# A change to a kernel

A Trainium2 kernel in Tile for eight cores. Each change is traced through the code before it is run; then its result is given, and at the end why.

## The inputs

From the reference program:

~~~python
kernel_name = 'mk_decoder_postln_d1_seqx_r2_c605c0'
~~~

The reference program's inputs, by name, type and shape, before any split over the cores:

~~~text
x: bfloat16 [8, 512, 512]
ctx_1024: bfloat16 [8, 120, 512]
L0_attn_Wq: bfloat16 [512, 512]
L0_attn_Wk: bfloat16 [512, 512]
L0_attn_Wv: bfloat16 [512, 512]
L0_attn_Wo: bfloat16 [512, 512]
L0_attn_bo: bfloat16 [512]
L0_xattn_Wq: bfloat16 [512, 512]
L0_xattn_bq: bfloat16 [512]
L0_xattn_Wk: bfloat16 [512, 512]
L0_xattn_bk: bfloat16 [512]
L0_xattn_Wv: bfloat16 [512, 512]
L0_xattn_bv: bfloat16 [512]
L0_xattn_Wo: bfloat16 [512, 512]
L0_xattn_bo: bfloat16 [512]
L0_ffn_Wq: bfloat16 [512, 512]
L0_ffn_keys: bfloat16 [4, 128, 2, 64]
L0_ffn_down_embed: bfloat16 [8192, 512]
L0_ffn_up_embed: bfloat16 [8192, 512]
L0_ffn_Wg: bfloat16 [2048, 512]
L0_ffn_Wu: bfloat16 [2048, 512]
L0_ffn_Wd: bfloat16 [512, 2048]
~~~

## The kernel

This version passes the check below.

~~~python
import numpy as np
import ml_dtypes
import concourse.bass as bass
import concourse.tile as tile
from concourse import mybir
BF = mybir.dt.bfloat16
F32 = mybir.dt.float32
U32 = mybir.dt.uint32
ACT = mybir.ActivationFunctionType
ALU = mybir.AluOpType
AX = mybir.AxisListType
N_CORES = 8
EPS = 1e-5
NG = 8
PLAN = [((0, 6), (6, 10), (16, 26), (70, 30), (50, 40)), ((4, 10), (16, 22), (40, 40), (105, 30), (92, 40)),
        ((14, 18), (34, 28), (72, 40), (140, 30), (132, 38)), ((32, 24), (60, 36), (104, 40), (165, 20), (172, 38))]
def input_shard_spec():
    cores = ("core_a", "core_b", "hbm")
    spec = {"x": (cores, None, None), "ctx_1024": (cores, None, None), "L0_ffn_Wd": (None, cores)}
    for n in ("L0_attn_Wq", "L0_attn_Wk", "L0_attn_Wv", "L0_attn_Wo", "L0_xattn_Wq", "L0_xattn_Wk", "L0_xattn_Wv",
              "L0_xattn_Wo", "L0_ffn_Wq", "L0_ffn_Wg", "L0_ffn_Wu"):
        spec[n] = (cores, None) if n in ("L0_ffn_Wg", "L0_ffn_Wu") else (("core_a", "core_b"), "hbm")
    return spec
def _consts():
    bf = ml_dtypes.bfloat16
    p = np.arange(128)
    ident = np.eye(128, dtype=np.float32)
    rotT = np.zeros((128, 128), np.float32)
    for j in range(64):
        rotT[2 * j + 1, 2 * j] = -1.0
        rotT[2 * j, 2 * j + 1] = 1.0
    sel = np.zeros((128, 4, 128), np.float32)
    for g in range(4):
        for c in range(4):
            sel[32 * g + c, c, :] = 1.0
    keep = np.where(p[None, :] >= p[:, None], 3.0e38, 0.0).astype(np.float32)
    inv = 1.0 / 10000.0 ** (np.arange(0, 32, 2, dtype=np.float32) / 32.0)
    ang = np.arange(512, dtype=np.float32)[None, :] * inv[(p % 32) // 2][:, None]
    cs = np.cos(ang).astype(np.float32)
    sn = np.sin(ang).astype(np.float32)
    mneg = np.where(p[:, None] >= p[None, :], 0.0, -320000.0).astype(np.float32)
    io8 = np.tile(np.arange(8, dtype=np.float32)[None, :], (128, 1))
    cb = np.concatenate([ident, rotT, sel.reshape(128, 512), keep, cs, mneg], axis=1).astype(bf)
    cf = np.concatenate([sn, io8], axis=1).astype(np.float32)
    return cb, cf
def kernel(tc: tile.TileContext, ins: dict, outs: list) -> None:
    nc = tc.nc
    V, S, G, T = nc.vector, nc.scalar, nc.gpsimd, nc.tensor
    out = outs[0]
    x_d = ins["x"][0]
    ctx_d = ins["ctx_1024"][0]
    cb_np, cf_np = _consts()
    cb_d = nc.inline_tensor(cb_np, "const_b")
    cf_d = nc.inline_tensor(cf_np, "const_f")
    from contextlib import ExitStack
    es = ExitStack()
    with es:
        const = es.enter_context(tc.sbuf_pool(name="const", bufs=1))
        wpool = es.enter_context(tc.sbuf_pool(name="w", bufs=1))
        work = es.enter_context(tc.sbuf_pool(name="work", bufs=2))
        ps_s = es.enter_context(tc.psum_pool(name="ps_s", bufs=2))
        ps_q = es.enter_context(tc.psum_pool(name="ps_q", bufs=2))
        ps_c = es.enter_context(tc.psum_pool(name="ps_c", bufs=2))
        ps_m = es.enter_context(tc.psum_pool(name="ps_m", bufs=1))
        ps_y = es.enter_context(tc.psum_pool(name="ps_y", bufs=1))
        dram = es.enter_context(tc.tile_pool(name="dram", bufs=1, space=bass.MemoryType.DRAM))
        table = dram.tile([8192, 1024], BF, name="table")
        stage_cm = tc.sbuf_pool(name="stage", bufs=1)
        stage = stage_cm.__enter__()
        GROUP = [list(range(8))]
        idt = const.tile([128, 128], BF, name="idt")
        nc.sync.dma_start(out=idt[:], in_=cb_d[:, 0:128])
        n1 = stage.tile([128, 4, 256], BF, name="n3", bufs=2)
        for a, wn in enumerate(("L0_attn_Wq", "L0_attn_Wk", "L0_attn_Wv", "L0_attn_Wo")):
            (nc.scalar if a % 2 == 0 else nc.sync).dma_start(out=n1[:, a, :], in_=ins[wn][:, :])
        x_b = const.tile([128, 4, 512], BF, name="x_b")
        nc.scalar.dma_start(out=x_b[:], in_=x_d.rearrange("(c p) d -> p c d", p=128))
        cb = const.tile([128, 1536], BF, name="cb")
        nc.sync.dma_start(out=cb[:, 128:1536], in_=cb_d[:, 128:1536])
        cf = const.tile([128, 520], F32, name="cf")
        nc.scalar.dma_start(out=cf[:], in_=cf_d[:, :])
        ident = idt[:]
        rotT = cb[:, 128:256]
        sel = cb[:, 256:768].rearrange("p (c n) -> p c n", c=4)
        keep = cb[:, 768:896]
        cosT = cb[:, 896:1408]
        sinT = cf[:, 0:512]
        mneg = cb[:, 1408:1536]
        id4 = const.tile([128, 128, 4], BF, name="id4")
        V.tensor_copy(id4[:], ident.unsqueeze(2).to_broadcast([128, 128, 4]))
        ident4 = id4[:]
        io8 = cf[:, 512:520]
        evac_n = [0]
        def evac(dst, src, scale=None):
            evac_n[0] += 1
            if scale is not None:
                S.activation(dst, src, ACT.Copy, scale=scale)
            elif evac_n[0] % 2:
                S.copy(dst, src)
            else:
                V.tensor_copy(dst, src)
        def gather_all(dst, src):
            with tc.collective(replica_groups=GROUP, shared_outs=[dst], sems=1) as cc:
                (recv,) = cc.sems
                cc.remote_dma_broadcast_einops(dst, src, remote_sem=recv, repeat="R p f -> S p R f")
                cc.wait_inc(recv, 16, acquire=[dst])
        def transpose_into(dst, srcs):
            n = srcs[0].shape[0]
            pt = ps_c.tile([128, 4, 128], BF, name="C")
            for k, src in enumerate(srcs):
                T.transpose(pt[:, k, 0:n], src, ident[0:n, 0:n])
            return pt[:, 0:len(srcs), 0:n]
        E1h = []
        for a in range(2):
            m1 = stage.tile([128, 4, 128], BF, name="m1", bufs=2)
            evac(m1[:], transpose_into(None, [n1[:, 2 * a + b, k * 128:(k + 1) * 128] for b in range(2) for k in range(2)]))
            E1 = (stage, wpool)[a].tile([128, 8, 512], BF, name="E1%d" % a)
            gather_all(E1[:], m1[:].rearrange("p j o -> p (j o)"))
            E1h.append(E1[:].rearrange("p (c h) (w k o) -> p w h k c o", h=2, w=2, k=2))
        def lhs_w(E, w, c, k):
            return E[:, w, k // 2, k % 2, c, :]
        def rhs_w(E, w, k):
            return E[:, w, k // 2, k % 2]
        xT = stage.tile([128, 4, 512], BF, name="xT")
        for c in range(4):
            evac(xT[:, c, :], transpose_into(None, [x_b[:, t, c * 128:(c + 1) * 128] for t in range(4)]).rearrange("p a b -> p (a b)"))
        n2 = stage.tile([128, 5, 256], BF, name="n2")
        for a, wn in enumerate(("L0_xattn_Wk", "L0_xattn_Wv", "L0_xattn_Wq", "L0_xattn_Wo", "L0_ffn_Wq")):
            nc.sync.dma_start(out=n2[:, a, :], in_=ins[wn][:, :])
        m2 = stage.tile([128, 10, 128], BF, name="m2")
        for js in ((0, 1, 2, 3), (4, 5, 6, 7), (8, 9)):
            evac(m2[:, js[0]:js[-1] + 1, :], transpose_into(None, [n2[:, j // 2, (j % 2) * 128:(j % 2 + 1) * 128] for j in js]))
        E2 = wpool.tile([128, 8, 1280], BF, name="E2")
        gather_all(E2[:], m2[:].rearrange("p j o -> p (j o)"))
        E2v = E2[:].rearrange("p (c h) (w k o) -> p w h k c o", h=2, w=5, k=2)
        pid = nc.sync.partition_id()
        tview = table[:, :].rearrange("(r p a j) d -> a p r (j d)", r=8, p=128, a=4)
        for a in range(4):
            tp, tn, tb = ((work, "P", 2), (work, "P", 2), (work, "P2", 1), (work, "act", 1))[a]
            tt = tp.tile([128, 2048], BF, name=tn, bufs=tb)
            tt = tt[:].rearrange("p (j d) -> p j d", j=2)
            for j, wn in enumerate(("L0_ffn_down_embed", "L0_ffn_up_embed")):
                src = ins[wn][bass.ds(pid * 1024, 1024), :].rearrange("(p a j) d -> a p j d", p=128, a=4)[a]
                nc.sync.dma_start(out=tt[:, :, j * 512:(j + 1) * 512], in_=src)
            gather_all(tview[a], tt.rearrange("p j d -> p (j d)"))
        brow = const.tile([128, 512], BF, name="brow")
        for g, wn in enumerate(("L0_attn_bo", "L0_xattn_bo", "L0_xattn_bv", "L0_xattn_bq")):
            nc.scalar.dma_start(out=brow[32 * g:32 * g + 1, :], in_=ins[wn][:].unsqueeze(0))
        def ones(g, n=128):
            return sel[32 * g:32 * g + 1, 0, 0:n]
        bk = const.tile([128, 4], BF, name="bk")
        with nc.allow_non_contiguous_dma("small bias"):
            nc.scalar.dma_start(out=bk[:], in_=ins["L0_xattn_bk"][:].rearrange("(c p) -> p c", p=128))
        SC2 = float(32 ** -0.5)
        kT = const.tile([128, 4, 512], BF, name="kT")
        qT_all = const.tile([128, 4, 512], BF, name="qT_all")
        v_a = const.tile([128, 4, 16, 33], BF, name="v_a")
        G.memset(v_a[:], 1.0)
        m_bufs = []
        for n in range(5):
            mb = const.tile([128, 128], BF, name="m_sb%d" % n)
            G.memset(mb[:], 0.0)
            m_bufs.append(mb)
        def rsqrt(dst, var):
            ve = work.tile([128, 1], F32, name="ve")
            V.tensor_scalar(ve[:], var, EPS, None, ALU.add)
            yi = work.tile([128, 1], U32, name="yi")
            V.tensor_scalar(yi[:], ve[:].bitcast(U32), -0.5, 1597463007.0, ALU.mult, ALU.add)
            cur = yi[:].bitcast(F32)
            a = work.tile([128, 1], F32, name="nra")
            b = work.tile([128, 1], F32, name="nrb")
            for n in range(2):
                V.scalar_tensor_tensor(a[:], cur, ve[:], cur, ALU.mult, ALU.mult)
                V.tensor_scalar(b[:], a[:], -0.5, 1.5, ALU.mult, ALU.add)
                if n < 1:
                    nx = work.tile([128, 1], F32, name="nrc")
                    V.tensor_tensor(nx[:], cur, b[:], ALU.mult)
                    cur = nx[:]
                else:
                    V.tensor_tensor(dst, cur, b[:], ALU.mult)
        def layernorm_stats(y):
            st = work.tile([128, 6], F32, name="st")
            V.bn_stats(st[:], y)
            ag = work.tile([128, 2], F32, name="ag")
            V.bn_aggr(ag[:], st[:])
            rs = work.tile([128, 1], F32, name="rs")
            rsqrt(rs[:], ag[:, 1:2])
            nm = work.tile([128, 1], F32, name="nm")
            V.scalar_tensor_tensor(nm[:], ag[:, 0:1], -1.0, rs[:], ALU.mult, ALU.mult)
            return ag, rs, nm
        def max_transposed(m_sb, name, bufs, ps, pn):
            mp = ps.tile([128, 4, 128], BF, name=pn)
            T.transpose(mp[:, 0, :], m_sb[:], ident)
            mT = work.tile([128, 128], BF, name=name, bufs=bufs)
            V.tensor_copy(mT[:], mp[:, 0, :])
            return mT
        def normalize(ov, h0, o_sb):
            rc = work.tile([128, 8], F32, name="rc")
            V.reciprocal(rc[:], ov[:, :, 32])
            V.tensor_tensor(o_sb[:, h0 * 32:h0 * 32 + 256].rearrange("p (h e) -> p h e", h=8), ov[:, :, 0:32],
                            rc[:].unsqueeze(2).to_broadcast([128, 8, 32]), ALU.mult)
        def self_max(i):
            nk = (i + 1) * 128
            qT = qT_all[:, :, i * 128:(i + 1) * 128]
            m_v = m_bufs[i][:].rearrange("p (g c) -> p g c", g=4)
            for c in range(4):
                for g2 in range(2):
                    sp = [ps_q.tile([128, 512], F32, name="Q") for j in range(2)]
                    for j in range(2):
                        g = 2 * g2 + j
                        T.matmul(sp[j][:, 0:nk], lhsT=qT[32 * g:32 * g + 32, c, :],
                                 rhs=kT[32 * g:32 * g + 32, c, 0:nk], start=True, stop=False)
                    for j in range(2):
                        T.matmul(sp[j][:, nk - 128:nk], lhsT=ident, rhs=mneg, start=False, stop=True)
                    for j in range(2):
                        V.tensor_reduce(m_v[:, 2 * g2 + j, c:c + 1], sp[j][:, 0:nk], AX.X, ALU.max, negate=True)
                    yield
            st[i]["mT"] = max_transposed(m_bufs[i], "mTs", 4, ps_m, "mm")
            yield
        def self_attention(i):
            nkt = i + 1
            nk = nkt * 128
            qT = qT_all[:, :, i * 128:(i + 1) * 128]
            mT = st[i]["mT"]
            o_sb = work.tile([128, 512], BF, name="o_sb")
            for c in range(4):
                Pt = work.tile([128, 2048], BF, name="P", bufs=2)
                P = Pt[:, 0:4 * nk].rearrange("p (g k q) -> p g k q", g=4, k=nkt)
                for g2 in range(2):
                    sp = [ps_s.tile([128, 512], F32, name="S") for j in range(2)]
                    for kt in range(nkt):
                        for j in range(2):
                            r = slice(64 * g2 + 32 * j, 64 * g2 + 32 * j + 32)
                            T.matmul(sp[j][:, kt * 128:(kt + 1) * 128], lhsT=kT[r, c, kt * 128:(kt + 1) * 128],
                                     rhs=qT[r, c, :], start=(kt == 0), stop=False)
                    for kt in range(nkt):
                        for j in range(2):
                            r = slice(64 * g2 + 32 * j, 64 * g2 + 32 * j + 32)
                            T.matmul(sp[j][:, kt * 128:(kt + 1) * 128], lhsT=sel[r, c, :],
                                     rhs=mT[r, :], start=False, stop=(kt == nkt - 1))
                    for j in range(2):
                        S.activation(P[:, 2 * g2 + j].rearrange("p k q -> p (k q)"), sp[j][:, 0:nk], ACT.Exp, scale=1.0 / 32.0)
                    yield
                pm = P[:, :, nkt - 1, :]
                V.tensor_tensor(pm, pm, keep.unsqueeze(1).to_broadcast([128, 4, 128]), ALU.min)
                if c % 2 == 0:
                    o = ps_m.tile([128, 512], F32, name="mm")
                    ov = o[:, 0:264].rearrange("p (h e) -> p h e", h=8)
                for g in range(4):
                    for kt in range(nkt):
                        T.matmul(ov[:, (c % 2) * 4 + g, :], lhsT=P[:, g, kt, :], rhs=v_a[:, kt, 4 * c + g, :],
                                 start=(kt == 0), stop=(kt == nkt - 1))
                if c % 2 == 1:
                    normalize(ov, 8 * (c // 2), o_sb)
                    yield
            return transpose4(o_sb[:], "oT", ps_m, "mm")
        def cross_attention(qT, keys, vals, masked_tile):
            kp = 120
            m_sb = m_bufs[4]
            m_v = m_sb[:].rearrange("p (g c) -> p g c", g=4)
            for gp2 in range(2):
                sp = [ps_c.tile([128, 512], F32, name="C") for j in range(2)]
                sv = [s[:].rearrange("p (c k) -> p c k", c=4)[:, :, 0:kp] for s in sp]
                for c in range(4):
                    for j in range(2):
                        g = gp2 * 2 + j
                        T.matmul(sv[j][:, c, :], lhsT=qT[32 * g:32 * g + 32, c, :],
                                 rhs=keys[32 * g:32 * g + 32, c, 0:kp], start=(c == 0 or not masked_tile), stop=not masked_tile)
                if masked_tile:
                    for j in range(2):
                        T.matmul(sv[j], lhsT=ident, rhs=mneg[:, 0:kp].unsqueeze(1).to_broadcast([128, 4, kp]),
                                 start=False, stop=True)
                for j in range(2):
                    V.tensor_reduce(m_v[:, 2 * gp2 + j, 0:4], sv[j], AX.X, ALU.max, negate=True)
                yield
            mT = max_transposed(m_sb, "mTc", 2, ps_c, "C")
            o_sb = work.tile([128, 512], BF, name="o_sb")
            yield
            Pt = work.tile([128, 2048], BF, name="P2", bufs=1)
            P = Pt[0:kp].rearrange("p (h q) -> p h q", h=16)
            for gp2 in range(2):
                sp = [ps_c.tile([128, 512], F32, name="C") for j in range(2)]
                for c in range(4):
                    for j in range(2):
                        g = gp2 * 2 + j
                        r = slice(32 * g, 32 * g + 32)
                        T.matmul(sp[j][0:kp, c * 128:(c + 1) * 128], lhsT=keys[r, c, 0:kp], rhs=qT[r, c, :],
                                 start=(c == 0), stop=False)
                for c in range(4):
                    for j in range(2):
                        g = gp2 * 2 + j
                        r = slice(32 * g, 32 * g + 32)
                        T.matmul(sp[j][0:kp, c * 128:(c + 1) * 128], lhsT=sel[r, c, 0:kp], rhs=mT[r, :],
                                 start=False, stop=(c == 3))
                pd = P.rearrange("p (c g) q -> p g c q", g=4)
                for j in range(2):
                    S.activation(pd[:, 2 * gp2 + j], sp[j][0:kp, :].rearrange("p (c q) -> p c q", c=4), ACT.Exp, scale=SC2)
                yield
            if masked_tile:
                V.tensor_tensor(P, P, keep[0:kp, :].unsqueeze(1).to_broadcast([kp, 16, 128]), ALU.min)
            for hf in range(2):
                o = ps_c.tile([128, 512], F32, name="C")
                ov = o[:, 0:264].rearrange("p (h e) -> p h e", h=8)
                for hh in range(8):
                    T.matmul(ov[:, hh, :], lhsT=P[:, hf * 8 + hh, :], rhs=vals[0:kp, 0, hf * 8 + hh, :],
                             start=True, stop=True)
                normalize(ov, 8 * hf, o_sb)
            yield
            return transpose4(o_sb[:], "oT", ps_c, "C")
        def transpose4(src, name, ps, pn):
            pt = ps.tile([128, 4, 128], BF, name=pn)
            for c in range(4):
                T.transpose(pt[:, c, :], src[:, c * 128:(c + 1) * 128], ident)
            dst = work.tile([128, 4, 128], BF, name=name, bufs={"hT": 3, "oT": 2}.get(name, 1))
            S.copy(dst[:], pt[:])
            return dst
        ctx_b = stage.tile([128, 512], BF, name="ctx_b")
        nc.sync.dma_start(out=ctx_b[0:120, :], in_=ctx_d)
        k2T = const.tile([128, 4, 120], BF, name="k2T")
        v2 = const.tile([128, 1, 16, 33], BF, name="v2")
        G.memset(v2[:], 1.0)
        kn = stage.tile([128, 2, 4, 64], BF, name="kn")
        for p in range(2):
            nc.sync.dma_start(out=kn[:, p], in_=ins["L0_ffn_keys"][:, :, p, :].rearrange("h k n -> k h n"))
        keysT = const.tile([128, 2, 2, 128], BF, name="keysT")
        def prep_cross():
            ctxT = stage.tile([128, 4, 120], BF, name="ctxT")
            V.tensor_copy(ctxT[:], transpose_into(None, [ctx_b[0:120, c * 128:(c + 1) * 128] for c in range(4)]))
            pk = ps_c.tile([128, 512], F32, name="C")
            pkv = pk[:].rearrange("p (c k) -> p c k", c=4)
            for c in range(4):
                for i in range(4):
                    T.matmul(pkv[:, c, 0:120], lhsT=lhs_w(E2v, 0, c, i), rhs=ctxT[:, i, :],
                             start=(i == 0), stop=(i == 3))
            V.tensor_tensor(k2T[:], pkv[:, :, 0:120], bk[:].unsqueeze(2).to_broadcast([128, 4, 120]), ALU.add)
            pv = ps_c.tile([128, 512], F32, name="C")
            for i in range(4):
                T.matmul(pv[0:120, :], lhsT=ctxT[:, i, :], rhs=rhs_w(E2v, 1, i), start=(i == 0), stop=False)
            T.matmul(pv[0:120, :], lhsT=ones(2, 120), rhs=brow[64:65, :], start=False, stop=True)
            S.copy(v2[0:120, 0, :, 0:32], pv[0:120, :].rearrange("p (h e) -> p h e", h=16))
        def prep_route():
            V.tensor_copy(keysT[:].rearrange("p a b k -> p (a b) k"), transpose_into(None, [
                kn[:, p, 2 * hh:2 * hh + 2, :].rearrange("k r n -> k (r n)") for p in range(2) for hh in range(2)]))
        def qkv():
            for c in range(4):
                for w, dst in ((0, qT_all), (1, kT)):
                    pq = (ps_s, ps_q)[w].tile([128, 512], F32, name="SQ"[w])
                    for k in range(4):
                        T.matmul(pq[:], lhsT=lhs_w(E1h[0], w, c, k), rhs=xT[:, k, :], start=(k == 0), stop=(k == 3))
                    qb = stage.tile([128, 512], BF, name="qb", bufs=2)
                    S.copy(qb[:], pq[:])
                    pr = ps_c.tile([128, 512], F32, name="C")
                    T.matmul(pr[:], lhsT=rotT, rhs=qb[:], start=True, stop=True)
                    t1 = stage.tile([128, 512], BF, name="t1", bufs=2)
                    t2 = stage.tile([128, 512], BF, name="t2", bufs=2)
                    V.tensor_tensor(t1[:], qb[:], cosT, ALU.mult)
                    V.tensor_tensor(t2[:], pr[:], sinT, ALU.mult)
                    V.tensor_tensor(dst[:, c, :], t1[:], t2[:], ALU.add)
            for i in range(4):
                pv = (ps_s, ps_q)[i % 2].tile([128, 512], F32, name="SQ"[i % 2])
                for k in range(4):
                    T.matmul(pv[:], lhsT=xT[:, k, i * 128:(i + 1) * 128], rhs=rhs_w(E1h[1], 0, k), start=(k == 0), stop=(k == 3))
                S.copy(v_a[:, i, :, 0:32], pv[:].rearrange("p (h e) -> p h e", h=16))
        def out_proj_ln(oT, WT, g, resid_b, resid, nm_):
            ps, pn = (ps_m, "mm") if nm_ == "x1" else (ps_c, "C")
            py = ps.tile([128, 512], F32, name=pn)
            T.matmul(py[:], lhsT=ones(g), rhs=brow[32 * g:32 * g + 1, :], start=True, stop=False)
            if resid_b is not None:
                T.matmul(py[:], lhsT=ident, rhs=resid_b, start=False, stop=False)
            for c in range(4):
                T.matmul(py[:], lhsT=oT[:, c, :], rhs=WT(c), start=False, stop=(c == 3))
            if resid is not None:
                y = work.tile([128, 512], F32, name="y", bufs=1)
                V.tensor_tensor(y[:], py[:], resid[:], ALU.add)
            else:
                y = py
            yield
            ag, rs, nm = layernorm_stats(y[:])
            xnb = work.tile([128, 512], BF, name=nm_ + "b", bufs=3 if nm_ == "x2" else 2)
            S.activation(xnb[:], y[:], ACT.Identity, bias=nm[:], scale=rs[:])
            xn = work.tile([128, 512], F32, name=nm_, bufs=1 if nm_ == "x2" else 2)
            if nm_ == "x2":
                V.tensor_scalar(xn[:], y[:], ag[:, 0:1], rs[:], ALU.subtract, ALU.mult)
            else:
                S.activation(xn[:], y[:], ACT.Identity, bias=nm[:], scale=rs[:])
            yield
            return xn, xnb
        def self_block(i):
            oT = yield from self_attention(i)
            yield
            st[i]["x1"] = yield from out_proj_ln(oT, lambda c: rhs_w(E1h[1], 1, c), 0, x_b[:, i, :], None, "x1")
        def cross_block(i):
            x1, x1b = st[i]["x1"]
            x1T = transpose4(x1b[:], "x1T", ps_c, "C")
            yield
            pq = ps_c.tile([128, 512], F32, name="C")
            for c in range(4):
                for k in range(4):
                    T.matmul(pq[:, c * 128:(c + 1) * 128], lhsT=lhs_w(E2v, 2, c, k),
                             rhs=x1T[:, k, :], start=(c == 0 and k == 0), stop=False)
            for c in range(4):
                T.matmul(pq[:, c * 128:(c + 1) * 128], lhsT=brow[96:97, c * 128:(c + 1) * 128], rhs=ones(3), start=False, stop=(c == 3))
            q2 = work.tile([128, 4, 128], BF, name="q2", bufs=1)
            S.copy(q2[:], pq[:].rearrange("p (c t) -> p c t", c=4))
            yield
            oT = yield from cross_attention(q2, k2T, v2, i == 0)
            yield
            st[i]["x2"] = yield from out_proj_ln(oT, lambda c: rhs_w(E2v, 3, c), 1, None, x1, "x2")
        def route(i):
            x2, x2b = st[i]["x2"]
            x2lo = work.tile([128, 512], BF, name="x2lo", bufs=3)
            V.tensor_tensor(x2lo[:], x2[:], x2b[:], ALU.subtract)
            hT = transpose4(x2b[:], "hT", ps_c, "C")
            lT = transpose4(x2lo[:], "lT", ps_c, "C")
            st[i]["hT"] = hT
            yield
            pq = ps_c.tile([128, 512], F32, name="C")
            for c in range(4):
                for k in range(4):
                    for n, src in ((0, hT), (1, lT)):
                        T.matmul(pq[:, c * 128:(c + 1) * 128], lhsT=lhs_w(E2v, 4, c, k),
                                 rhs=src[:, k, :], start=(k == 0 and n == 0), stop=(k == 3 and n == 1))
            qh = work.tile([128, 512], BF, name="qh", bufs=1)
            S.copy(qh[:], pq[:])
            ql = work.tile([128, 512], BF, name="ql", bufs=1)
            V.tensor_tensor(ql[:], pq[:], qh[:], ALU.subtract)
            yield
            sm = [ps_c.tile([128, 512], F32, name="C") for r in range(2)]
            for p in range(2):
                for hh in range(2):
                    c = 2 * p + hh
                    for n, q in ((0, qh), (1, ql)):
                        for r in range(2):
                            rr = slice(64 * r, 64 * r + 64)
                            T.matmul(sm[r][:, c * 128:(c + 1) * 128], lhsT=q[rr, c * 128:(c + 1) * 128],
                                     rhs=keysT[rr, p, hh, :], start=(n == 0), stop=(n == 1))
            sv = work.tile([128, 2, 4, 8], F32, name="sv")
            si = work.tile([128, 2, 4, 8], U32, name="si")
            for p in range(2):
                for h in range(4):
                    hh, r = h // 2, h % 2
                    src = sm[r][:, (2 * p + hh) * 128:(2 * p + hh + 1) * 128]
                    V.max(sv[:, p, h, :], src)
                    V.max_index(si[:, p, h, :], sv[:, p, h, :], src)
                yield
            yield
            alls = work.tile([128, 4, 8, 8], F32, name="alls", bufs=1)
            V.tensor_tensor(alls[:], sv[:, 0].unsqueeze(3).to_broadcast([128, 4, 8, 8]),
                            sv[:, 1].unsqueeze(2).to_broadcast([128, 4, 8, 8]), ALU.add)
            ts = work.tile([128, 4, 8], F32, name="ts")
            tp = work.tile([128, 4, 8], U32, name="tp")
            for h in range(4):
                a = alls[:, h].rearrange("p a b -> p (a b)")
                V.max(ts[:, h, :], a)
                V.max_index(tp[:, h, :], ts[:, h, :], a)
            yield
            eq = work.tile([128, 32, 8], F32, name="eq", bufs=1)
            cc = [None, None]
            for n in range(2):
                pi = work.tile([128, 32], U32, name="pi%d" % n)
                if n == 0:
                    V.tensor_scalar(pi[:], tp[:].rearrange("p a b -> p (a b)"), 3, None, ALU.logical_shift_right)
                else:
                    V.tensor_scalar(pi[:], tp[:].rearrange("p a b -> p (a b)"), 7, None, ALU.bitwise_and)
                V.tensor_tensor(eq[:], pi[:].unsqueeze(2).to_broadcast([128, 32, 8]),
                                io8.unsqueeze(1).to_broadcast([128, 32, 8]), ALU.is_equal)
                V.tensor_tensor(eq[:].rearrange("p (h k) i -> p h k i", h=4), eq[:].rearrange("p (h k) i -> p h k i", h=4),
                                si[:, n].unsqueeze(2).to_broadcast([128, 4, 8, 8]), ALU.mult)
                ci = work.tile([128, 32], F32, name="ci%d" % n)
                V.tensor_reduce(ci[:], eq[:], AX.X, ALU.add)
                cc[n] = ci
            ef = work.tile([128, 32], F32, name="ef")
            V.scalar_tensor_tensor(ef[:], cc[0][:], 128.0, cc[1][:], ALU.mult, ALU.add)
            ei = work.tile([128, 32], U32, name="ei")
            V.tensor_scalar(ei[:], ef[:], 8191.0, None, ALU.min)
            d = work.tile([128, 4, 8], F32, name="d")
            V.tensor_tensor(d[:], ts[:], ts[:, :, 0:1].to_broadcast([128, 4, 8]), ALU.subtract)
            S.activation(d[:], d[:], ACT.Exp)
            dn = work.tile([128, 4], F32, name="dn")
            V.tensor_reduce(dn[:], d[:], AX.X, ALU.add)
            V.reciprocal(dn[:], dn[:])
            pw = work.tile([128, 4, 8], F32, name="pw")
            V.scalar_tensor_tensor(pw[:], d[:], 0.5, dn[:].unsqueeze(2).to_broadcast([128, 4, 8]), ALU.mult, ALU.mult)
            st[i]["r"] = (x2b, ei, pw, x2lo)
            yield
        def experts(i):
            x2b, ei, pw, x2lo = st[i]["r"]
            y = ps_y.tile([128, 512], F32, name="Y")
            T.matmul(y[:], lhsT=ident, rhs=x2b[:], start=True, stop=False)
            T.matmul(y[:], lhsT=ident, rhs=x2lo[:], start=False, stop=False)
            w = work.tile([128, 32], F32, name="wdot")
            cf_ = work.tile([128, 32], BF, name="coef")
            pwf = pw[:].rearrange("p h k -> p (h k)")
            for h in range(8):
                if h == (6, 6, 6, 4)[i]:
                    act = st[i]["act"]
                    for f in range(16):
                        T.matmul(y[:], lhsT=act[:, f, :], rhs=E3[:, f // 2, 2048 + (f % 2) * 512:2048 + (f % 2) * 512 + 512],
                                 start=False, stop=False)
                rows = []
                for k in range(0, 4, 2):
                    s = h * 4 + k
                    gt = gp.tile([128, 2, 1024], BF, name="gt")
                    for n in range(2):
                        off = bass.IndirectOffsetOnAxis(ap=ei[:, s + n:s + n + 1], axis=0)
                        G.indirect_dma_start(out=gt[:, n, :], out_offset=None, in_=table[:, :], in_offset=off)
                        rows.append(gt[:, n, 512:1024])
                    junk = work.tile([128, 2, 512], BF, name="junk")
                    V.tensor_tensor(junk[:], gt[:, :, 0:512], x2b[:].unsqueeze(1).to_broadcast([128, 2, 512]), ALU.mult)
                    for n in range(2):
                        S.activation(junk[:, n], junk[:, n], ACT.Copy, accum_out=w[:, s + n:s + n + 1])
                hs = slice(h * 4, h * 4 + 4)
                t8 = work.tile([128, 4], F32, name="t8")
                S.activation(t8[:], w[:, hs], ACT.Tanh, scale=0.5)
                V.scalar_tensor_tensor(t8[:], t8[:], 1.0, w[:, hs], ALU.add, ALU.mult)
                V.tensor_tensor(cf_[:, hs], t8[:], pwf[:, hs], ALU.mult)
                dg = work.tile([128, 128, 4], BF, name="dg", bufs=2)
                V.tensor_tensor(dg[:], ident4, cf_[:, hs].unsqueeze(1).to_broadcast([128, 128, 4]), ALU.mult)
                for k in range(4):
                    T.matmul(y[:], lhsT=dg[:, :, k], rhs=rows[k], start=False, stop=(h == 7 and k == 3))
                yield
            st[i]["y"] = y
        def mlp(i):
            hT = st[i]["hT"]
            act = work.tile([128, 2048], BF, name="act", bufs=1)
            act = act[:].rearrange("p (f t) -> p f t", f=16)
            for fb in range(4):
                gu = [ps_s.tile([128, 512], F32, name="S") for j in range(2)]
                for j in range(2):
                    for f in range(4):
                        ff = fb * 4 + f
                        for k in range(4):
                            T.matmul(gu[j][:, f * 128:(f + 1) * 128], lhsT=E3[:, ff // 2, j * 1024 + k * 256 + (ff % 2) * 128:j * 1024 + k * 256 + (ff % 2) * 128 + 128],
                                     rhs=hT[:, k, :], start=(k == 0), stop=(k == 3))
                th = work.tile([128, 512], F32, name="th", bufs=1)
                S.activation(th[:], gu[0][:], ACT.Tanh, scale=0.5)
                V.scalar_tensor_tensor(th[:], th[:], 1.0, gu[0][:], ALU.add, ALU.mult)
                V.tensor_tensor(act[:, fb * 4:fb * 4 + 4, :].rearrange("p f t -> p (f t)"), th[:], gu[1][:], ALU.mult)
                yield
            st[i]["act"] = act
        def finish(i):
            y = st[i]["y"]
            ag, rs, nm = layernorm_stats(y[:])
            mine = work.tile([128, 512], BF, name="mine")
            S.activation(mine[:], y[:], ACT.Identity, bias=nm[:], scale=rs[:])
            every = gp.tile([128, 8, 512], BF, name="every", bufs=1)
            with tc.collective(replica_groups=[list(range(8))], shared_outs=[every[:]], sems=1) as cc:
                (recv,) = cc.sems
                cc.remote_dma_broadcast_einops(every[:], mine[:], remote_sem=recv, repeat="R p f -> S p R f")
                cc.wait_inc(recv, 16, acquire=[every[:]])
            for r in range(0, 8, 2):
                (nc.sync if r % 4 == 0 else nc.scalar if i == 3 else nc.sync).dma_start(
                    out=out[r:r + 2, i * 128:(i + 1) * 128, :].rearrange("r p d -> p r d"), in_=every[:, r:r + 2, :])
        st = [{} for _ in range(4)]
        def seq(*gens):
            for g in gens:
                yield from g
        def merge(streams):
            live = [[r, g, t, d / n] for r, g, t, d, n in streams]
            while live:
                cur = min((e for e in live if e[0]()), key=lambda e: e[2])
                try:
                    next(cur[1])
                    cur[2] += cur[3]
                except StopIteration:
                    live.remove(cur)
        def lazy(fn, i):
            yield from fn(i)
        qkv()
        m3 = stage.tile([128, 3072], BF, name="m3")
        for j, wn in enumerate(("L0_ffn_Wg", "L0_ffn_Wu")):
            n3 = stage.tile([128, 2, 512], BF, name="n3", bufs=2)
            nc.scalar.dma_start(out=n3[:], in_=ins[wn].rearrange("(h p) i -> p h i", p=128))
            for h in range(2):
                dst = m3[:, j * 1024:(j + 1) * 1024].rearrange("p (k h o) -> p h k o", k=4, h=2)[:, h]
                evac(dst, transpose_into(None, [n3[:, h, k * 128:(k + 1) * 128] for k in range(4)]))
        n4 = stage.tile([128, 4, 256], BF, name="n3", bufs=2)
        nc.scalar.dma_start(out=n4[:], in_=ins["L0_ffn_Wd"].rearrange("(c p) f -> p c f", p=128))
        for h in range(2):
            evac(m3[:, 2048 + h * 512:2048 + (h + 1) * 512].rearrange("p (c d) -> p c d", c=4),
                 transpose_into(None, [n4[:, c, h * 128:(h + 1) * 128] for c in range(4)]), 0.5)
        E3 = wpool.tile([128, 8, 3072], BF, name="E3")
        gather_all(E3[:], m3[:])
        prep_cross()
        prep_route()
        stage_cm.__exit__(None, None, None)
        gp = es.enter_context(tc.sbuf_pool(name="gath", bufs=NG, reuse_waits="tile"))
        def has(i, key):
            return lambda: key in st[i]
        def ex_fin(i):
            yield from experts(i)
            finish(i)
        streams = []
        for i in range(4):
            (l, m), (a, b), (c, d), (e, f), (g, h) = PLAN[i]
            streams.append((lambda: True, self_max(i), l, m, 9))
            streams.append((has(i, "mT"), self_block(i), a, b, 14))
            streams.append((has(i, "x1"), seq(lazy(cross_block, i), lazy(route, i)), c, d, 18))
            streams.append((lambda i=i: "hT" in st[i] and (i == 0 or "y" in st[i - 1]), mlp(i), e, f, 4))
            streams.append((lambda i=i: "r" in st[i] and "act" in st[i] and (i == 0 or "y" in st[i - 1]), ex_fin(i), g, h, 8))
        merge(streams)
~~~

## The check

Each version is built for the chip and then run in the instruction-level simulator with its race detector on. The run must end, and the outputs must be finite and agree with the reference within bounds. A version can fail by a data race, a semaphore race, a deadlock, NaN or inf, wrong values, a read of memory that it has not written, or a refusal by the build. The simulator fills memory that was never written with NaN and refuses most reads of bytes that still belong to an earlier tile. Tile gives a tile its slot at its first write; tiles of one tag take their slots in the order in which the code first writes them, while other ready work may be reordered; a deadlock over slots is found when the kernel is built.

## Change 1, to the kernel above

~~~diff
--- before.py
+++ after.py
@@ -598,4 +598,5 @@
             streams.append((has(i, "x1"), seq(lazy(cross_block, i), lazy(route, i)), c, d, 18))
             streams.append((lambda i=i: "hT" in st[i] and (i == 0 or "y" in st[i - 1]), mlp(i), e, f, 4))
             streams.append((lambda i=i: "r" in st[i] and "act" in st[i] and (i == 0 or "y" in st[i - 1]), ex_fin(i), g, h, 8))
-        merge(streams)
+        with tc.manual_schedule(engines={mybir.EngineType.PE, mybir.EngineType.DVE, mybir.EngineType.Activation}):
+            merge(streams)
~~~

### Trace

1. The diff has one hunk. `merge(streams)` moves inside `with tc.manual_schedule(engines={... PE, ... DVE, ... Activation})`. No tile, shape, index, tag, semaphore or DMA is edited. What is touched is the order of the TensorE, VectorE and ScalarE instructions traced by the five stream kinds. By the call's name and arguments these keep the written order per engine. GpSimd and the DMA issuers on Sync are not listed.

2. What written order demands. If a tile's first write needs a slot whose holder still has accesses written later on the same engine, free scheduling may run those accesses first. A fixed engine order may not. So the test is: is any tag's first write traced while all its slots hold tiles with later accesses? The order comes from `cur = min(... key=lambda e: e[2])`, with `e[2]` starting at the PLAN start and growing by `d / n`.

3. Gates. `self_max(i)` yields 9 times: eight `(c, g2)` passes, then `max_transposed` as pass 8. Steps are 6/9, 10/9, 18/9 and 24/9, so pass 8 falls at 5.33, 12.89, 30.00 and 53.33. Self blocks start at 6, 16, 34 and 60, each after its `mT`, with steps 0.714, 1.571, 2.0 and 2.571. They end near 15.3, 36.4, 60 and 93.4, before the cross starts 16, 40, 72 and 104. None of these gates delays a stream.

4. Tag "C", two slots. The only pair held over a yield is `sm`, written in cross/route pass 13 and read through pass 14. Stream 0 reaches pass 14 at 36.2 and stream 1 starts at 40. Stream 1 reaches it at 71.1 and stream 2 starts at 72. Stream 2 reaches it at 103.1 and stream 3 starts at 104. The next stream's `x1T` transpose always follows the reads, so "C" closes on these numbers.

5. SBUF tags held long. `hT`, three slots: the fourth is written at 104 + 11 × 2.22 = 128.4. `mlp(0)` ends at 100, and `experts(0)`, at 50 and gated by `act`, then runs straight through. `pw` and `ei`, two slots: index 2 comes at 109.8, after experts 0. Index 3 comes at 141.8, after experts 1 near 135. `act`, one slot: `"y" in st[i - 1]` puts each `mlp` after the previous experts' reads. These close.

6. Tag "mm" comes from `ps_m` with `bufs=1`, and three users share it. One is `o = ps_m.tile([128, 512], F32, name="mm")` in self_attention. Another is `max_transposed(m_bufs[i], "mTs", 4, ps_m, "mm")`. The third is the "x1" `py` with the `oT` transpose. Does the self-max transpose ever fall inside an open `o` or `py`?

7. Self-block passes: passes 0 and 1 are c=0 scores. Pass 2 writes `ov` for c=0 and starts c=1. Pass 3 is c=1 scores. Pass 4 writes `ov` for c=1 and normalizes. Passes 5 and 6 are c=2 scores. Pass 7 writes the new `o` for c=2. Pass 8 is c=3 scores. Pass 9 writes `ov` for c=3 and normalizes. Pass 10 is the transpose, and 11 to 12 hold `py`. The slot is held from 2 to 4, 7 to 9 and 11 to 12.

8. First trip: block 0 has pass 9 at 12.43 and pass 10 at 13.14. `self_max(1)` transposes at 12.89, between them, with "mm" free. Last one: `self_max(3)` at 53.33 lies between block 2's pass 9 (52) and pass 10 (54), also free.

9. Middle trip: block 1 has pass 7 at 16 + 7 × 1.571 = 27.00, pass 8 at 28.57 and pass 9 at 30.14. `self_max(2)` reaches pass 8 at 14 + 8 × 2 = 30.00. So its `T.transpose(mp[:, 0, :], m_sb[:], ident)` is traced before block 1's pass 9, while `o` is half filled.

10. In fixed TensorE order the transpose waits for the only "mm" slot. That slot is released after `normalize(ov, 8 * (c // 2), o_sb)`, which needs the c=3 matmuls `T.matmul(ov[:, (c % 2) * 4 + g, :], ...)`. Those stand behind the transpose on TensorE. That is a cycle, which no GpSimd or DMA reordering breaks. Without the block, the c=3 matmuls could be scheduled ahead of the waiting transpose.

11. Weighing: the cycle follows from printed PLAN numbers and `bufs=1`, and is certain if written order is kept. No operand or address changed, so no value fault competes. The forecast is a deadlock over the "mm" slot, likely found at the build.

Verdict before the run: it deadlocks (chance of passing: 6 in 100).

### Result

The version deadlocked.

~~~text
concourse.bass_interp.DeadlockException: Deadlock detected!
Tile mm_1117 (needed by I-1118, InstMatmult from kernel.py::193) is waiting for a slot of tag 'mm' (without tag= or offset=, a tile's tag is its name) of pool 'ps_m' (bufs=1); all of that tag's slots are held by mm_1060.
If the tiles on a line above must be live at the same time, raise bufs= for their tag or give some of them another tag.
Core 0, ins I-1120, InstTensorCopy from kernel.py::195 deadlocked waiting for instruction I-1118, InstMatmult from kernel.py::193 to complete in instruction I-1120
Core 0, ins I-1121, InstTensorTensor from kernel.py::245 deadlocked waiting for instruction I-1120, InstTensorCopy from kernel.py::195 to start in instruction I-1121
Core 0, ins I-1122, InstMatmult from kernel.py::251 deadlocked waiting for instruction I-1118, InstMatmult from kernel.py::193 to start in instruction I-1122
Core 0, ins I-1123, InstMatmult from kernel.py::251 deadlocked waiting for instruction I-1121, InstTensorTensor from kernel.py::245 to complete in instruction I-1123
Core 0, ins I-1123, InstMatmult from kernel.py::251 deadlocked waiting for instruction I-1122, InstMatmult from kernel.py::251 to start in instruction I-1123
Core 0, ins I-1124, InstMatmult from kernel.py::251 deadlocked waiting for instruction I-1123, InstMatmult from kernel.py::251 to start in instruction I-1124
Core 0, ins I-1125, InstMatmult from kernel.py::251 deadlocked waiting for instruction I-1121, InstTensorTensor from kernel.py::245 to complete in instruction I-1125
Core 0, ins I-1126, InstMatmult from kernel.py::251 deadlocked waiting for instruction I-1123, Ins
~~~

## Trying a fix

Step 9 found this fault: mm_1117, needed by the transpose I-1118, is the self-max tile, and mm_1060 is the half-filled `o`. I-1121 and I-1122 are the `keep` minimum and first `ov` matmul queued behind it. The transpose needs a slot outside "mm"; "Q" is never held across a yield.

~~~diff
--- before.py
+++ after.py
@@ -216,5 +216,5 @@
                         V.tensor_reduce(m_v[:, 2 * g2 + j, c:c + 1], sp[j][:, 0:nk], AX.X, ALU.max, negate=True)
                     yield
-            st[i]["mT"] = max_transposed(m_bufs[i], "mTs", 4, ps_m, "mm")
+            st[i]["mT"] = max_transposed(m_bufs[i], "mTs", 4, ps_q, "Q")
             yield
         def self_attention(i):
~~~

Every "Q" pair is reduced before its yield, so the transpose finds its slot freed by earlier work. "mm" is left to the self blocks: block 1 ends its `py` at 34.86 and block 2 first writes "mm" at 38; the other blocks do not meet. PSUM stays at eight banks, and a 1 KiB tile fits a "Q" slot. A second cycle under another tag, hidden by this one, is the remaining risk, but the pass counts show none. Chance of passing: 88 in 100.

The patched version passed the check.

The pass confirms that moving the self-max transpose to "Q" cures the deadlock for the check, with the manual order kept whole; the patched version was not run on a chip. It adds no order beyond the slots: the transpose now shares the two "Q" slots with the score pairs, and leaves "mm" to the self blocks. A different start or step for `self_max(2)` in PLAN is another place to mend, not tested here.

## Why change 1 failed

The deciding rule is that, under a kept engine order, a tile's first write may not wait for a slot whose holder still needs an access that stands, in a kept order, behind that write or behind an instruction that waits for it. It comes from the code and the message together. The original kernel has the same PLAN and the same written collision. What protected it was the freedom to run the c=3 matmuls ahead of the waiting transpose on TensorE, and their `keep` minimum and `normalize` ahead of the transpose's copy on VectorE.

On a chip. The build stops while the instructions are being ordered, so no program exists and nothing reaches a chip.

The trace in hindsight. Step 9 decided it: 30.00 falls before 30.14, with `o` open since 27.00; step 10 closed the cycle. Recounting confirms steps 3 and 8. The "C" times of step 4 and the `hT`, `pw` and `act` order of step 5 also hold, and the patched version, which keeps the manual order, showed no second cycle.

Steps 1, 2 and 11 took the kept order from the name of `manual_schedule`, whose body is not printed; the message's waits "to start" bear it out. The trace named no second fault.

To carry over. When a change fixes engine order over interleaved generators, compute the traced time of every first write to each shared tag, and look for one that comes while all of the tag's slots are held by tiles with accesses still to come. It deadlocks if the release of every such slot needs an instruction that stands, in a kept order, behind that first write or behind something that waits for it. A single-slot PSUM tag shared by two streams, such as "mm", is the place to begin.
